# A change to a kernel

A Trainium2 kernel in Tile for eight cores. Each change is traced through the code before it is run; then its result is given, and at the end why.

## The inputs

From the reference program:

~~~python
kernel_name = 'mk_prb_d1_jaxref_r8_b42707'
_drawn_inputs = setup_float32
def setup_float32(seed: int=0):
    np.random.seed(seed)
    _w = jnp.asarray
    def _L0_attn_setup():
        import jax, jax.numpy as jnp
        import numpy as np
        B, T, D, R = (4, 256, 128, 32)
        key = jax.random.key(0)
        kx, ku = jax.random.split(key)
        x = jax.random.normal(kx, (B, T, D), dtype=jnp.float32)
        U = jax.random.normal(ku, (D, R), dtype=jnp.float32) * 0.05
        return {'x': x, 'U': U}
    _L0_attn_in = _L0_attn_setup()
    def _L0_ffn_setup():
        import jax, jax.numpy as jnp
        import numpy as np
        B, S, H = (4, 256, 128)
        E, K = (8, 2)
        I_R, I_S = (4 * H, 8 * H)
        CAP_FACTOR = 1.25
        SCALE = 1.0
        key = jax.random.key(0)
        ks = jax.random.split(key, 9)
        std = 0.02
        return {'x': jax.random.normal(ks[0], (B, S, H), jnp.float32), 'router_w': std * jax.random.normal(ks[1], (E, H), jnp.float32), 'rg': std * jax.random.normal(ks[2], (E, H, I_R), jnp.float32), 'ru': std * jax.random.normal(ks[3], (E, H, I_R), jnp.float32), 'rd': std * jax.random.normal(ks[4], (E, I_R, H), jnp.float32), 'sg': std * jax.random.normal(ks[5], (H, I_S), jnp.float32), 'su': std * jax.random.normal(ks[6], (H, I_S), jnp.float32), 'sd': std * jax.random.normal(ks[7], (I_S, H), jnp.float32)}
    _L0_ffn_in = _L0_ffn_setup()
    _d = {'L0_attn_x': _L0_attn_in['x'], 'L0_attn_U': _L0_attn_in['U'], 'L0_ffn_router_w': _L0_ffn_in['router_w'], 'L0_ffn_rg': _L0_ffn_in['rg'], 'L0_ffn_ru': _L0_ffn_in['ru'], 'L0_ffn_rd': _L0_ffn_in['rd'], 'L0_ffn_sg': _L0_ffn_in['sg'], 'L0_ffn_su': _L0_ffn_in['su'], 'L0_ffn_sd': _L0_ffn_in['sd']}
    _x0 = _d['L0_attn_x']
    _d['L0_attn_x'] = jax.random.normal(jax.random.fold_in(jax.random.key(0), 1), (4, 512, 128), dtype=_x0.dtype)
    del _x0
    return _d
def setup_float32(seed=0):
    import zlib
    import numpy as np
    out = dict(_drawn_inputs(seed))
    spreads = {}
    factors = {'L0_attn_U': 8.0,
     'L0_ffn_router_w': 8.0,
     'L0_ffn_rg': 8.0,
     'L0_ffn_ru': 8.0,
     'L0_ffn_rd': 8.0,
     'L0_ffn_sg': 6.802,
     'L0_ffn_su': 6.762,
     'L0_ffn_sd': 6.765}
    for name, (base, spread) in spreads.items():
        noise = np.random.default_rng([zlib.crc32(name.encode()), seed]).standard_normal(out[name].shape)
        drawn = base * np.exp(spread * noise) if base else spread * noise
        out[name] = jnp.asarray(drawn.astype(out[name].dtype))
    for name, factor in factors.items():
        out[name] = (out[name] * factor).astype(out[name].dtype)
    return out
def setup_inputs():
    return {k: jnp.asarray(v).astype(jnp.bfloat16) for k, v in setup_float32(0).items()}
~~~

## The kernel

This version passes the check below.

~~~python
import concourse.bass as bass
from concourse import mybir
A = mybir.AluOpType
F = mybir.ActivationFunctionType
AX = mybir.AxisListType
BF = mybir.dt.bfloat16
FH = mybir.dt.float16
FP = mybir.dt.float32
ENG = mybir.EngineType
CAP = 320
CHUNKS = [(0, 128), (128, 128), (256, 64)]
BIG = 512.0
OFFMAX = 400.0
LN_EPS = 1e-5
RMS_EPS = 1.1920928955078125e-07
NR = 137
def input_shard_spec():
    return {
        "L0_attn_x": (("core_a", "core_b"), "hbm", None),
        "L0_ffn_rg": (("core_a", "core_b", "hbm"), None, None),
        "L0_ffn_ru": (("core_a", "core_b", "hbm"), None, None),
        "L0_ffn_rd": (("core_a", "core_b", "hbm"), None, None),
    }
def kernel(tc, ins, outs):
    nc = tc.nc
    with (
        tc.sbuf_pool(name="sb", bufs=1) as sb,
        tc.psum_pool(name="ps", bufs=1) as ps,
        tc.manual_schedule(engines={ENG.PE, ENG.Activation, ENG.DVE, ENG.Pool, ENG.SP}),
    ):
        body(tc, nc, sb, ps, ins, outs)
def body(tc, nc, sb, ps, ins, outs):
    V, G, T, SC = nc.vector, nc.gpsimd, nc.tensor, nc.scalar
    x_d = ins["L0_attn_x"][:, :, :].rearrange("a (p i) h -> (a p) i h", i=2)
    out_d = outs[0][:, :, :].flatten_outer_dims().rearrange("(r p i) h -> p r (i h)", r=8, i=2)
    def S(shape, dtype, name):
        return sb.tile(shape, dtype, name=name)
    def P(shape, dtype, name, tag, bufs):
        return ps.tile(shape, dtype, name=name, tag=tag, bufs=bufs)
    x = S([128, 2, 128], BF, "x")
    nc.sync.dma_start(out=x[:], in_=x_d)
    rw = S([8, 128], BF, "rw")
    SC.dma_start(out=rw[:], in_=ins["L0_ffn_router_w"][:, :])
    sg = S([128, 1024], BF, "sg")
    nc.sync.dma_start(out=sg[:], in_=ins["L0_ffn_sg"][:, :])
    su = S([128, 1024], BF, "su")
    nc.sync.dma_start(out=su[:], in_=ins["L0_ffn_su"][:, :])
    rg = S([128, 512], BF, "rg")
    nc.sync.dma_start(out=rg[:], in_=ins["L0_ffn_rg"][:, :, :].rearrange("e h i -> h (e i)"))
    ru = S([128, 512], BF, "ru")
    nc.sync.dma_start(out=ru[:], in_=ins["L0_ffn_ru"][:, :, :].rearrange("e h i -> h (e i)"))
    rd = S([128, 4, 128], BF, "rd")
    nc.sync.dma_start(out=rd[:], in_=ins["L0_ffn_rd"][:, :, :].rearrange("e (p k) h -> p (e k) h", k=4))
    sd = S([128, 8, 128], BF, "sd")
    nc.sync.dma_start(out=sd[:], in_=ins["L0_ffn_sd"][:, :].rearrange("(p k) h -> p k h", k=8))
    u = S([128, 32], BF, "u")
    nc.sync.dma_start(out=u[:], in_=ins["L0_attn_U"][:, :])
    SC.preload_act_table(F.Silu)
    ones_b = S([128, 128], BF, "ones_b")
    V.memset(ones_b[:], 1.0)
    wz = S([128, 512], BF, "wz")
    V.memset(wz[:], 0.0)
    pid_v = V.partition_id()
    pid_t = T.partition_id()
    ident = S([128, 128], BF, "ident")
    G.affine_select(out=ident[:], in_=ones_b[:], pattern=[[-1, 128]], compare_op=A.is_equal,
                    fill=0.0, base=0, channel_multiplier=1)
    tri_i = S([128, 128], BF, "tri_i")
    G.affine_select(out=tri_i[:], in_=ones_b[:], pattern=[[1, 128]], compare_op=A.is_ge,
                    fill=0.0, base=0, channel_multiplier=-1)
    tri_s = S([128, 128], BF, "tri_s")
    G.affine_select(out=tri_s[:], in_=ones_b[:], pattern=[[1, 128]], compare_op=A.is_gt,
                    fill=0.0, base=0, channel_multiplier=-1)
    nhalf = S([128, 4], FP, "nhalf")
    G.memset(nhalf[:], -0.5)
    iota_c = S([128, 128, 16], FH, "iota_c")
    G.iota(iota_c[:], [[1, 128], [0, 16]], base=int(BIG) + 1, channel_multiplier=0,
           allow_small_or_imprecise_dtypes=True)
    rmask = S([128, 16], FP, "rmask")
    V.memset(rmask[:, 0:8], 1.0)
    V.memset(rmask[:, 8:16], 0.0)
    zero8 = S([128, 8], FP, "zero8")
    V.memset(zero8[:], 0.0)
    offs = S([128, 9], FP, "offs")
    V.memset(offs[:, 0:1], 0.0)
    nones = S([32, 34], FP, "nones")
    V.memset(nones[:], 0.0)
    V.memset(nones[:, 0:1], -1.0)
    V.memset(nones[:, 33:34], -0.5)
    kt = S([33, 512], BF, "kt")
    V.memset(kt[32:33, :], 1.0)
    qt = S([33, 256], BF, "qt")
    cidx = S([128, 3], FP, "cidx")
    identh = S([128, 128], FH, "identh")
    pwarm = P([128, 512], FP, "pwarm", "gu", 4)
    def warm(n, cols=128):
        for _ in range(n):
            T.matmul(pwarm[:, 0:cols], lhsT=ones_b[:], rhs=wz[:, 0:cols], start=True, stop=True)
    msg = S([128, 24], FP, "msg")
    msg_all = S([128, 8, 24], FP, "msg_all")
    xn = S([128, 2, NR], BF, "xn")
    xn_all = S([128, 8, 2, NR], BF, "xn_all")
    eo = [S([n, 128], BF, f"eo{k}") for k, (_, n) in enumerate(CHUNKS)]
    eo_all = [S([n, 8, 128], BF, f"eo_all{k}") for k, (_, n) in enumerate(CHUNKS)]
    fin = S([128, 256], BF, "fin")
    fin_all = S([128, 8, 256], BF, "fin_all")
    V.memset(xn[:, :, 128:129], 1.0)
    warm(4, 512)
    shared = [msg_all[:], xn_all[:]] + [t[:] for t in eo_all] + [fin_all[:]]
    with tc.collective(replica_groups=[list(range(8))], shared_outs=shared, sems=6) as cc:
        s_msg, s_xn, s_e0, s_e1, s_e2, s_fin = cc.sems
        s_e = [s_e0, s_e1, s_e2]
        pid_g = G.partition_id()
        prw = P([128, 8], BF, "prw", "b", 1)
        T.transpose(prw[:], rw[:], ident[0:8, 0:8])
        pxt = P([128, 2, 128], BF, "pxt", "sm", 2)
        for i in range(2):
            T.transpose(pxt[:, i], x[:, i], ident[:])
        xt = S([128, 2, 128], BF, "xt")
        rwt = S([128, 8], BF, "rwt")
        SC.copy(rwt[:], prw[:])
        SC.copy(xt[:], pxt[:])
        st = S([128, 2, 6], FP, "st")
        mv = S([128, 2, 2], FP, "mv")
        for i in range(2):
            V.bn_stats(st[:, i], x[:, i])
        for i in range(2):
            V.bn_aggr(mv[:, i], st[:, i])
        pv = S([128, 4], FP, "pv")
        V.tensor_scalar(pv[:, 0:2], mv[:, :, 1], LN_EPS, None, A.add)
        V.tensor_scalar(pv[:, 2:4], mv[:, :, 1], 1.0 + RMS_EPS, RMS_EPS * LN_EPS, A.mult, A.add)
        rs = S([128, 4], FP, "rs")
        G.tensor_tensor(rs[:], pv[:], nhalf[:], A.pow)
        pws = P([128, 8], FP, "pws", "b", 1)
        T.matmul(pws[:], lhsT=ones_b[:], rhs=rwt[:], start=True, stop=True)
        pl = P([128, 2, 8], FP, "pl", "a", 1)
        for i in range(2):
            T.matmul(pl[:, i], lhsT=xt[:, i], rhs=rwt[:], start=True, stop=True)
        warm(6)
        corr = S([128, 2, 8], FP, "corr")
        for i in range(2):
            V.tensor_scalar(corr[:, i], pws[:], mv[:, i, 0:1], None, A.mult)
        lg = S([128, 2, 8], FP, "lg")
        m8 = S([128, 2, 8], FP, "m8")
        V.tensor_tensor(lg[:], pl[:], corr[:], A.subtract)
        for i in range(2):
            V.max(m8[:, i], lg[:, i])
        sel = S([128, 2, 8], BF, "sel")
        V.tensor_tensor(sel[:], lg[:], m8[:, :, 1:2].to_broadcast([128, 2, 8]), A.is_ge)
        pp = P([128, 2, 8], FP, "pp", "b", 1)
        T.matmul(pp[:], lhsT=tri_i[:], rhs=sel[:, 0:1, :].to_broadcast([128, 2, 8]), start=True, stop=False)
        T.matmul(pp[:, 1], lhsT=tri_i[:], rhs=sel[:, 1], start=False, stop=False)
        T.matmul(pp[:, 0], lhsT=tri_s[:], rhs=sel[:, 1], start=False, stop=True)
        pc = P([128, 8], FP, "pc", "a", 1)
        T.matmul(pc[:], lhsT=ones_b[:], rhs=sel[:, 0], start=True, stop=False)
        T.matmul(pc[:], lhsT=ones_b[:], rhs=sel[:, 1], start=False, stop=True)
        warm(4)
        sm = S([128, 2], FP, "sm")
        V.tensor_tensor(sm[:], m8[:, :, 0], m8[:, :, 1], A.add)
        V.tensor_scalar(xn[:, 0, 0:128], x[:, 0], mv[:, 0, 0:1], rs[:, 0:1], A.subtract, A.mult)
        msg_q = msg[:, 0:16].rearrange("p (i e) -> p i e", i=2)
        V.scalar_tensor_tensor(msg_q, pp[:], BIG, sel[:], A.add, A.mult)
        SC.copy(msg[:, 16:24], pc[:])
        n_msg = cc.remote_dma_broadcast_einops(msg_all[:], msg[:], remote_sem=s_msg, repeat="R p f -> S p R f")
        zb = S([128, 2], FP, "zb")
        V.scalar_tensor_tensor(zb[:], sm[:], -0.5, rs[:, 2:4], A.mult, A.mult)
        V.tensor_scalar(xn[:, 1, 0:128], x[:, 1], mv[:, 1, 0:1], rs[:, 1:2], A.subtract, A.mult)
        th = S([128, 2, 8], FP, "th")
        for i in range(2):
            SC.activation(th[:, i], lg[:, i], F.Tanh, scale=rs[:, 2 + i:3 + i], bias=zb[:, i:i + 1])
        V.tensor_scalar(xn[:, :, 129:137], th[:], 0.5, 0.5, A.mult, A.add)
        n_xn = cc.remote_dma_broadcast_einops(xn_all[:].rearrange("p r i h -> p r (i h)"), xn[:].rearrange("p i h -> p (i h)"),
                                              remote_sem=s_xn, repeat="R p f -> S p R f")
        cc.wait_inc(s_msg, n_msg, acquire=[msg_all[:]])
        cc.wait_inc(s_xn, n_xn, acquire=[xn_all[:]])
        pxn = P([128, 2, 128], BF, "pxn", "sm", 2)
        for i in range(2):
            T.transpose(pxn[:, i], xn[:, i, 0:128], ident[:])
        xnt = S([128, 256], BF, "xnt")
        SC.copy(xnt[:], pxn[:].rearrange("p i t -> p (i t)"))
        hs = S([128, 8, 256], BF, "hs")
        sgs = S([128, 8, 256], BF, "sgs")
        pus = []
        def shared_gu(c):
            pg = P([128, 2, 256], FP, f"pg{c}", "gu", 4)
            pu = P([128, 2, 256], FP, f"pu{c}", "gu", 4)
            pus.append(pu)
            for j in range(2):
                T.matmul(pg[:, j], lhsT=sg[:, 2 * c + j::8], rhs=xnt[:], start=True, stop=True)
            for j in range(2):
                T.matmul(pu[:, j], lhsT=su[:, 2 * c + j::8], rhs=xnt[:], start=True, stop=True)
            SC.activation(sgs[:, 2 * c:2 * c + 2], pg[:], F.Silu)
            if c < 2:
                pus[c] = S([128, 2, 256], BF, f"sus{c}")
                SC.copy(pus[c][:], pu[:])
        def shared_mult(c, eng):
            eng.tensor_tensor(hs[:, 2 * c:2 * c + 2], sgs[:, 2 * c:2 * c + 2], pus[c][:], A.mult)
        shared_gu(0)
        shared_gu(1)
        V.tensor_tensor_scan(offs[:, 1:9], msg_all[:, :, bass.ds(pid_v + 16, 1)].rearrange("p r o -> p (r o)"),
                             zero8[:], 0.0, A.add, A.add)
        sc = S([128, 3, 16], FH, "sc")
        sc0 = sc[:, 0].rearrange("p (r i) -> p r i", i=2)
        for i in range(2):
            V.scalar_tensor_tensor(
                sc0[:, :, i], offs[:, 0:8], OFFMAX,
                msg_all[:, :, bass.ds(pid_v + 8 * i, 1)].rearrange("p r o -> p (r o)"), A.min, A.add)
        oh = [S([128, n, 16], BF, f"oh{k}") for k, (_, n) in enumerate(CHUNKS)]
        def onehot(k, h):
            n = CHUNKS[k][1]
            a, b = 8 * h, 8 * h + 8
            V.tensor_tensor(oh[k][:, :, a:b], iota_c[:, 0:n, a:b],
                            sc[:, k, a:b].unsqueeze(1).to_broadcast([128, n, 8]), A.is_equal)
        onehot(0, 0)
        for k in range(1, 3):
            V.tensor_scalar(sc[:, k], sc[:, 0], -float(CHUNKS[k][0]), None, A.add)
        onehot(0, 1)
        onehot(1, 0)
        onehot(1, 1)
        onehot(2, 0)
        onehot(2, 1)
        G.tensor_copy(identh[:], ident[:])
        G.iota(cidx[:], [[128, 3]], base=int(BIG) + 1, channel_multiplier=1,
               allow_small_or_imprecise_dtypes=True)
        own = S([128, 8, 8], FP, "own")
        G.tensor_tensor(own[:], msg_all[:, :, 16:24].rearrange("p r e -> p e r"),
                        rmask[:, bass.ds(8 - pid_g, 8)].unsqueeze(1).to_broadcast([128, 8, 8]), A.mult)
        offo = S([128, 8], FP, "offo")
        V.tensor_reduce(offo[:], own[:], AX.X, A.add)
        gpos = S([128, 2, 8], FH, "gpos")
        V.scalar_tensor_tensor(gpos[:], offo[:].unsqueeze(1).to_broadcast([128, 2, 8]), OFFMAX, msg_q, A.min, A.add)
        shared_mult(0, G)
        shared_mult(1, G)
        xg = [S([n, 128], BF, f"xg{k}") for k, (_, n) in enumerate(CHUNKS)]
        xgt = [S([128, n], BF, f"xgt{k}") for k, (_, n) in enumerate(CHUNKS)]
        eg = [S([128, 4, n], BF, f"eg{k}") for k, (_, n) in enumerate(CHUNKS)]
        eh = [S([128, 4, n], BF, f"eh{k}") for k, (_, n) in enumerate(CHUNKS)]
        wv = S([128, 3], FP, "wv")
        pe, peu = [None] * 3, [None] * 3
        def gather(k):
            n = CHUNKS[k][1]
            pxg = P([n, NR], FP, f"pxg{k}", "sm", 2)
            for t in range(16):
                T.matmul(pxg[:], lhsT=oh[k][:, :, t], rhs=xn_all[:, t // 2, t % 2, :], start=(t == 0), stop=(t == 15))
            SC.copy(xg[k][:], pxg[:, 0:128])
            V.tensor_copy(wv[0:n, k:k + 1], pxg[:, bass.ds(pid_v + 129, 1)])
        def gate_up(k):
            n = CHUNKS[k][1]
            pxgt = P([128, n], BF, f"pxgt{k}", "sm", 2)
            T.transpose(pxgt[:], xg[k][:], ident[0:n, 0:n])
            V.tensor_copy(xgt[k][:], pxgt[:])
            peg = P([128, 4, n], FP, f"peg{k}", "gu", 4)
            peu[k] = P([128, 4, n], FP, f"peu{k}", "gu", 4)
            for j in range(4):
                T.matmul(peg[:, j], lhsT=rg[:, j::4], rhs=xgt[k][:], start=True, stop=True)
            for j in range(4):
                T.matmul(peu[k][:, j], lhsT=ru[:, j::4], rhs=xgt[k][:], start=True, stop=True)
            SC.activation(eg[k][:], peg[:], F.Silu)
        def down(k):
            n = CHUNKS[k][1]
            V.tensor_tensor(eh[k][:], eg[k][:], peu[k][:], A.mult)
            pe[k] = P([n, 128], FP, f"pe{k}", "sm", 2)
            for j in range(4):
                T.matmul(pe[k][:], lhsT=eh[k][:, j], rhs=rd[:, j], start=(j == 0), stop=(j == 3))
        def send(k):
            n = CHUNKS[k][1]
            SC.activation(eo[k][:], pe[k][:], F.Copy, scale=wv[0:n, k:k + 1])
            n_e = cc.remote_dma_broadcast_einops(eo_all[k][:], eo[k][:], remote_sem=s_e[k], repeat="R p f -> S p R f")
            cc.wait_inc(s_e[k], n_e, acquire=[eo_all[k][:]])
        gather(0)
        gather(1)
        gate_up(0)
        gather(2)
        gate_up(1)
        down(0)
        send(0)
        gate_up(2)
        down(1)
        send(1)
        down(2)
        send(2)
        shared_gu(2)
        shared_mult(2, V)
        shared_gu(3)
        shared_mult(3, V)
        posb = S([128, 2, 8, 128], FH, "posb")
        for i in range(2):
            for half in range(2):
                pb = P([128, 4, 128], FP, f"pb{i}{half}", "gu", 4)
                for j in range(4):
                    e = half * 4 + j
                    T.matmul(pb[:, j], lhsT=gpos[:, i, e:e + 1].to_broadcast([128, 128]), rhs=identh[:], start=True, stop=True)
                SC.copy(posb[:, i, half * 4:half * 4 + 4], pb[:])
        gk = []
        for k, (c0, n) in enumerate(CHUNKS):
            g = S([n, 2, 8, 128], BF, f"g{k}")
            V.tensor_scalar(g[:].rearrange("p i e t -> p (i e t)"), posb[0:n].rearrange("p i e t -> p (i e t)"),
                            cidx[0:n, k:k + 1], None, A.is_equal)
            gk.append(g)
        kb = (pid_t // 2) * 2
        pkx = P([128, 512], BF, "pkx", "sm", 2)
        for j in range(4):
            T.transpose(pkx[:, j * 128:(j + 1) * 128],
                        xn_all[:, bass.ds(kb + j // 2, 1), j % 2, 0:128].rearrange("p r h -> p (r h)"), ident[:])
        xkt = S([128, 512], BF, "xkt")
        SC.copy(xkt[:], pkx[:])
        py = P([32, 512], FP, "py", "sm", 2)
        T.matmul(py[:], lhsT=u[:], rhs=xkt[:], start=True, stop=True)
        SC.copy(kt[0:32], py[:])
        pqy = P([32, 256], FP, "pqy", "sm", 2)
        T.matmul(pqy[:], lhsT=u[:], rhs=xnt[:], start=True, stop=True)
        SC.copy(qt[0:32], pqy[:])
        ysq = S([32, 768], FP, "ysq")
        G.tensor_tensor(ysq[:, 512:768], qt[0:32], qt[0:32], A.mult)
        G.tensor_tensor(ysq[:, 0:512], kt[0:32], kt[0:32], A.mult)
        pnq = P([33, 256], FP, "pnq", "sm", 2)
        T.matmul(pnq[:], lhsT=nones[:, 1:34], rhs=ysq[:, 512:768], start=True, stop=True)
        V.tensor_copy(qt[32:33, :], pnq[32:33, :])
        pnj = P([128, 4], FP, "pnj", "sm", 2)
        for j in range(4):
            T.matmul(pnj[:, j:j + 1], lhsT=ysq[:, j * 128:(j + 1) * 128], rhs=nones[:, 0:1], start=True, stop=True)
        nj = S([128, 4], FP, "nj")
        V.tensor_copy(nj[:], pnj[:])
        pr = S([128, 4, 256], BF, "pr")
        for c in range(2):
            psc = P([128, 2, 256], FP, f"psc{c}", "gu", 4)
            for j in range(2):
                kk = 2 * c + j
                T.matmul(psc[:, j], lhsT=kt[:, kk * 128:(kk + 1) * 128], rhs=qt[:], start=True, stop=True)
                SC.activation(pr[:, kk], psc[:, j], F.Exp, scale=2.0, bias=nj[:, kk:kk + 1])
        base = S([128, 2, 128], FP, "base")
        rinv = S([128, 2], FP, "rinv")
        for i in range(2):
            pav = P([128, 129], FP, f"pav{i}", "sm", 2)
            for j in range(4):
                T.matmul(pav[:], lhsT=pr[:, j, i * 128:(i + 1) * 128],
                         rhs=xn_all[:, bass.ds(kb + j // 2, 1), j % 2, 0:129].rearrange("p r h -> p (r h)"),
                         start=(j == 0), stop=(j == 3))
            V.reciprocal(rinv[:, i:i + 1], pav[:, 128:129])
            V.scalar_tensor_tensor(base[:, i], pav[:, 0:128], rinv[:, i:i + 1], x[:, i], A.mult, A.add)
        po = [P([128, 128], FP, "po0", "a", 1), P([128, 128], FP, "po1", "b", 1)]
        for i in range(2):
            for k in range(8):
                T.matmul(po[i][:], lhsT=hs[:, k, i * 128:(i + 1) * 128], rhs=sd[:, k], start=(k == 0), stop=False)
        for k, (c0, n) in enumerate(CHUNKS):
            for i in range(2):
                for e in range(8):
                    T.matmul(po[i][:], lhsT=gk[k][:, i, e], rhs=eo_all[k][:, e], start=False, stop=(k == 2 and e == 7))
        for i in range(2):
            V.tensor_tensor(fin[:, i * 128:(i + 1) * 128], base[:, i], po[i][:], A.add)
        n_f = cc.remote_dma_broadcast_einops(fin_all[:], fin[:], remote_sem=s_fin, repeat="R p f -> S p R f")
        cc.wait_inc(s_fin, n_f, acquire=[fin_all[:]])
    nc.sync.dma_start(out=out_d, in_=fin_all[:])
~~~

## The check

Each version is built for the chip and then run in the instruction-level simulator with its race detector on. The run must end, and the outputs must be finite and agree with the reference within bounds. A version can fail by a data race, a semaphore race, a deadlock, NaN or inf, wrong values, a read of memory that it has not written, or a refusal by the build. The simulator fills memory that was never written with NaN and refuses most reads of bytes that still belong to an earlier tile. Tile gives a tile its slot at its first write; tiles of one tag take their slots in the order in which the code first writes them, while other ready work may be reordered; a deadlock over slots is found when the kernel is built. The race detector takes semaphore waits and drains, with what follows from them, as order. Queue order serves between TensorE's matmuls and transposes, except in the row-tile case below; on another engine it does not order a compute instruction's write after an earlier compute instruction's read, whatever the distance. It also counts as data races, when nothing orders them, two engines on one PSUM bank and 32-partition quadrant, reads included; two matmuls from different row tiles of one tiling mode into one bank and quadrant; and two Pool instructions in which different Q7 cores both read or both write the same 16 partitions, the cores being counted from each operand's start partition. A wait on an engine's compute instruction covers its earlier compute instructions. Most reads of SBUF or PSUM bytes last written under another tensor's name are refused, padding included.

## Change 1, to the kernel above

~~~diff
--- before.py
+++ after.py
@@ -13,7 +13,7 @@
 OFFMAX = 400.0
 LN_EPS = 1e-5
 RMS_EPS = 1.1920928955078125e-07
-NR = 137
+NR = 130
 def input_shard_spec():
     return {
         "L0_attn_x": (("core_a", "core_b"), "hbm", None),
@@ -53,15 +53,14 @@
     nc.sync.dma_start(out=rd[:], in_=ins["L0_ffn_rd"][:, :, :].rearrange("e (p k) h -> p (e k) h", k=4))
     sd = S([128, 8, 128], BF, "sd")
     nc.sync.dma_start(out=sd[:], in_=ins["L0_ffn_sd"][:, :].rearrange("(p k) h -> p k h", k=8))
-    u = S([128, 32], BF, "u")
-    nc.sync.dma_start(out=u[:], in_=ins["L0_attn_U"][:, :])
+    u = S([128, 128], BF, "u")
+    SC.dma_start(out=u[:, 0:32], in_=ins["L0_attn_U"][:, :])
     SC.preload_act_table(F.Silu)
     ones_b = S([128, 128], BF, "ones_b")
     V.memset(ones_b[:], 1.0)
     wz = S([128, 512], BF, "wz")
     V.memset(wz[:], 0.0)
     pid_v = V.partition_id()
-    pid_t = T.partition_id()
     ident = S([128, 128], BF, "ident")
     G.affine_select(out=ident[:], in_=ones_b[:], pattern=[[-1, 128]], compare_op=A.is_equal,
                     fill=0.0, base=0, channel_multiplier=1)
@@ -83,43 +82,53 @@
     V.memset(zero8[:], 0.0)
     offs = S([128, 9], FP, "offs")
     V.memset(offs[:, 0:1], 0.0)
-    nones = S([32, 34], FP, "nones")
+    nones = S([32, 128], FP, "nones")
     V.memset(nones[:], 0.0)
-    V.memset(nones[:, 0:1], -1.0)
-    V.memset(nones[:, 33:34], -0.5)
-    kt = S([33, 512], BF, "kt")
-    V.memset(kt[32:33, :], 1.0)
-    qt = S([33, 256], BF, "qt")
+    for c in (32, 64, 96):
+        V.memset(nones[:, c:c + 1], -0.5)
+    kq = S([128, 256], BF, "kq")
+    qt = S([97, 256], BF, "qt")
     cidx = S([128, 3], FP, "cidx")
     identh = S([128, 128], FH, "identh")
-    pwarm = P([128, 512], FP, "pwarm", "gu", 4)
-    def warm(n, cols=128):
+    pwarm = P([128, 512], FP, "pwarm", "b", 1)
+    def warm(n, cols=128, tile=None):
         for _ in range(n):
-            T.matmul(pwarm[:, 0:cols], lhsT=ones_b[:], rhs=wz[:, 0:cols], start=True, stop=True)
+            T.matmul((pwarm if tile is None else tile)[:, 0:cols], lhsT=ones_b[:], rhs=wz[:, 0:cols], start=True, stop=True)
     msg = S([128, 24], FP, "msg")
     msg_all = S([128, 8, 24], FP, "msg_all")
     xn = S([128, 2, NR], BF, "xn")
     xn_all = S([128, 8, 2, NR], BF, "xn_all")
+    w = S([128, 16], BF, "w")
+    w_all = S([128, 8, 16], BF, "w_all")
+    kq_all = S([128, 8, 256], BF, "kq_all")
     eo = [S([n, 128], BF, f"eo{k}") for k, (_, n) in enumerate(CHUNKS)]
     eo_all = [S([n, 8, 128], BF, f"eo_all{k}") for k, (_, n) in enumerate(CHUNKS)]
     fin = S([128, 256], BF, "fin")
     fin_all = S([128, 8, 256], BF, "fin_all")
-    V.memset(xn[:, :, 128:129], 1.0)
-    warm(4, 512)
-    shared = [msg_all[:], xn_all[:]] + [t[:] for t in eo_all] + [fin_all[:]]
-    with tc.collective(replica_groups=[list(range(8))], shared_outs=shared, sems=6) as cc:
-        s_msg, s_xn, s_e0, s_e1, s_e2, s_fin = cc.sems
+    V.memset(xn[:, :, 128:130], 1.0)
+    V.memset(u[:, 32:128], 0.0)
+    V.memset(qt[:], 0.0)
+    V.memset(qt[64:65, :], 1.0)
+    V.memset(qt[96:97, :], 1.0)
+    warm(3, 512)
+    shared = [msg_all[:], xn_all[:], w_all[:], kq_all[:]] + [t[:] for t in eo_all] + [fin_all[:]]
+    with tc.collective(replica_groups=[list(range(8))], shared_outs=shared, sems=8) as cc:
+        s_msg, s_xn, s_w, s_kq, s_e0, s_e1, s_e2, s_fin = cc.sems
         s_e = [s_e0, s_e1, s_e2]
         pid_g = G.partition_id()
-        prw = P([128, 8], BF, "prw", "b", 1)
+        def bcast(dst, src, sem):
+            n = cc.remote_dma_broadcast_einops(dst, src, remote_sem=sem, repeat="R p f -> S p R f")
+            cc.wait_inc(sem, n, acquire=[dst])
+        pxt = P([128, 2, 128], BF, "pxt", "sm", 2)
+        for i in range(2):
+            T.transpose(pxt[:, i], x[:, i], ident[:])
+        prw = P([128, 8], BF, "prw", "sm", 2)
         T.transpose(prw[:], rw[:], ident[0:8, 0:8])
-        pxt = P([128, 2, 128], BF, "pxt", "sm", 2)
-        for i in range(2):
-            T.transpose(pxt[:, i], x[:, i], ident[:])
         xt = S([128, 2, 128], BF, "xt")
         rwt = S([128, 8], BF, "rwt")
+        SC.copy(xt[:], pxt[:])
         SC.copy(rwt[:], prw[:])
-        SC.copy(xt[:], pxt[:])
+        warm(3)
         st = S([128, 2, 6], FP, "st")
         mv = S([128, 2, 2], FP, "mv")
         for i in range(2):
@@ -131,12 +140,13 @@
         V.tensor_scalar(pv[:, 2:4], mv[:, :, 1], 1.0 + RMS_EPS, RMS_EPS * LN_EPS, A.mult, A.add)
         rs = S([128, 4], FP, "rs")
         G.tensor_tensor(rs[:], pv[:], nhalf[:], A.pow)
-        pws = P([128, 8], FP, "pws", "b", 1)
+        pws = P([128, 8], FP, "pws", "sm", 2)
         T.matmul(pws[:], lhsT=ones_b[:], rhs=rwt[:], start=True, stop=True)
         pl = P([128, 2, 8], FP, "pl", "a", 1)
         for i in range(2):
             T.matmul(pl[:, i], lhsT=xt[:, i], rhs=rwt[:], start=True, stop=True)
-        warm(6)
+        pid_t = T.partition_id()
+        warm(4)
         corr = S([128, 2, 8], FP, "corr")
         for i in range(2):
             V.tensor_scalar(corr[:, i], pws[:], mv[:, i, 0:1], None, A.mult)
@@ -147,187 +157,205 @@
             V.max(m8[:, i], lg[:, i])
         sel = S([128, 2, 8], BF, "sel")
         V.tensor_tensor(sel[:], lg[:], m8[:, :, 1:2].to_broadcast([128, 2, 8]), A.is_ge)
-        pp = P([128, 2, 8], FP, "pp", "b", 1)
+        pp = P([128, 2, 8], FP, "pp", "sm", 2)
         T.matmul(pp[:], lhsT=tri_i[:], rhs=sel[:, 0:1, :].to_broadcast([128, 2, 8]), start=True, stop=False)
         T.matmul(pp[:, 1], lhsT=tri_i[:], rhs=sel[:, 1], start=False, stop=False)
         T.matmul(pp[:, 0], lhsT=tri_s[:], rhs=sel[:, 1], start=False, stop=True)
         pc = P([128, 8], FP, "pc", "a", 1)
         T.matmul(pc[:], lhsT=ones_b[:], rhs=sel[:, 0], start=True, stop=False)
         T.matmul(pc[:], lhsT=ones_b[:], rhs=sel[:, 1], start=False, stop=True)
-        warm(4)
-        sm = S([128, 2], FP, "sm")
-        V.tensor_tensor(sm[:], m8[:, :, 0], m8[:, :, 1], A.add)
+        warm(2)
         V.tensor_scalar(xn[:, 0, 0:128], x[:, 0], mv[:, 0, 0:1], rs[:, 0:1], A.subtract, A.mult)
         msg_q = msg[:, 0:16].rearrange("p (i e) -> p i e", i=2)
         V.scalar_tensor_tensor(msg_q, pp[:], BIG, sel[:], A.add, A.mult)
         SC.copy(msg[:, 16:24], pc[:])
-        n_msg = cc.remote_dma_broadcast_einops(msg_all[:], msg[:], remote_sem=s_msg, repeat="R p f -> S p R f")
+        bcast(msg_all[:], msg[:], s_msg)
+        V.tensor_scalar(xn[:, 1, 0:128], x[:, 1], mv[:, 1, 0:1], rs[:, 1:2], A.subtract, A.mult)
+        bcast(xn_all[:].rearrange("p r i h -> p r (i h)"), xn[:].rearrange("p i h -> p (i h)"), s_xn)
+        G.tensor_copy(identh[:], ident[:])
+        G.iota(cidx[:], [[128, 3]], base=int(BIG) + 1, channel_multiplier=1,
+               allow_small_or_imprecise_dtypes=True)
+        sm = S([128, 2], FP, "sm")
         zb = S([128, 2], FP, "zb")
+        V.tensor_tensor(sm[:], m8[:, :, 0], m8[:, :, 1], A.add)
         V.scalar_tensor_tensor(zb[:], sm[:], -0.5, rs[:, 2:4], A.mult, A.mult)
-        V.tensor_scalar(xn[:, 1, 0:128], x[:, 1], mv[:, 1, 0:1], rs[:, 1:2], A.subtract, A.mult)
-        th = S([128, 2, 8], FP, "th")
-        for i in range(2):
-            SC.activation(th[:, i], lg[:, i], F.Tanh, scale=rs[:, 2 + i:3 + i], bias=zb[:, i:i + 1])
-        V.tensor_scalar(xn[:, :, 129:137], th[:], 0.5, 0.5, A.mult, A.add)
-        n_xn = cc.remote_dma_broadcast_einops(xn_all[:].rearrange("p r i h -> p r (i h)"), xn[:].rearrange("p i h -> p (i h)"),
-                                              remote_sem=s_xn, repeat="R p f -> S p R f")
-        cc.wait_inc(s_msg, n_msg, acquire=[msg_all[:]])
-        cc.wait_inc(s_xn, n_xn, acquire=[xn_all[:]])
         pxn = P([128, 2, 128], BF, "pxn", "sm", 2)
         for i in range(2):
             T.transpose(pxn[:, i], xn[:, i, 0:128], ident[:])
+        warm(3)
         xnt = S([128, 256], BF, "xnt")
         SC.copy(xnt[:], pxn[:].rearrange("p i t -> p (i t)"))
+        th = S([128, 2, 8], FP, "th")
+        for i in range(2):
+            SC.activation(th[:, i], lg[:, i], F.Tanh, scale=rs[:, 2 + i:3 + i], bias=zb[:, i:i + 1])
+        V.tensor_scalar(w[:], th[:].rearrange("p i e -> p (i e)"), 0.5, 0.5, A.mult, A.add)
+        bcast(w_all[:], w[:], s_w)
         hs = S([128, 8, 256], BF, "hs")
         sgs = S([128, 8, 256], BF, "sgs")
-        pus = []
-        def shared_gu(c):
+        pus, pgs = [], []
+        def shared_mm(c):
             pg = P([128, 2, 256], FP, f"pg{c}", "gu", 4)
             pu = P([128, 2, 256], FP, f"pu{c}", "gu", 4)
+            pgs.append(pg)
             pus.append(pu)
             for j in range(2):
                 T.matmul(pg[:, j], lhsT=sg[:, 2 * c + j::8], rhs=xnt[:], start=True, stop=True)
             for j in range(2):
                 T.matmul(pu[:, j], lhsT=su[:, 2 * c + j::8], rhs=xnt[:], start=True, stop=True)
-            SC.activation(sgs[:, 2 * c:2 * c + 2], pg[:], F.Silu)
+        def shared_silu(c):
+            SC.activation(sgs[:, 2 * c:2 * c + 2], pgs[c][:], F.Silu)
             if c < 2:
-                pus[c] = S([128, 2, 256], BF, f"sus{c}")
-                SC.copy(pus[c][:], pu[:])
+                sus = S([128, 2, 256], BF, f"sus{c}")
+                SC.copy(sus[:], pus[c][:])
+                pus[c] = sus
         def shared_mult(c, eng):
             eng.tensor_tensor(hs[:, 2 * c:2 * c + 2], sgs[:, 2 * c:2 * c + 2], pus[c][:], A.mult)
-        shared_gu(0)
-        shared_gu(1)
+        py = P([128, 256], FP, "py", "a", 1)
+        T.matmul(py[:], lhsT=u[:], rhs=xnt[:], start=True, stop=True)
+        shared_mm(0)
+        SC.copy(kq[0:32], py[0:32])
+        shared_silu(0)
+        ysq = S([32, 256], FP, "ysq")
+        G.tensor_tensor(ysq[:], kq[0:32], kq[0:32], A.mult)
+        shared_mm(1)
+        pn = P([128, 256], FP, "pn", "a", 1)
+        T.matmul(pn[:], lhsT=u[:], rhs=xnt[:], start=True, stop=False)
+        T.matmul(pn[:], lhsT=nones[:], rhs=ysq[:], start=False, stop=True)
+        shared_silu(1)
+        SC.copy(kq[32:64], pn[32:64])
+        SC.copy(kq[64:128], pn[64:128])
+        G.tensor_copy(qt[0:33], kq[0:33])
+        G.memset(kq[32:33, :], 1.0)
         V.tensor_tensor_scan(offs[:, 1:9], msg_all[:, :, bass.ds(pid_v + 16, 1)].rearrange("p r o -> p (r o)"),
                              zero8[:], 0.0, A.add, A.add)
         sc = S([128, 3, 16], FH, "sc")
-        sc0 = sc[:, 0].rearrange("p (r i) -> p r i", i=2)
-        for i in range(2):
-            V.scalar_tensor_tensor(
-                sc0[:, :, i], offs[:, 0:8], OFFMAX,
-                msg_all[:, :, bass.ds(pid_v + 8 * i, 1)].rearrange("p r o -> p (r o)"), A.min, A.add)
+        V.scalar_tensor_tensor(
+            sc[:, 0].rearrange("p (r i) -> p r i", i=2), offs[:, 0:8].unsqueeze(2).to_broadcast([128, 8, 2]), OFFMAX,
+            msg_all[:, :, 0:16].rearrange("p r (i e) -> p r i e", i=2)[:, :, :, bass.ds(pid_v, 1)].rearrange("p r i o -> p r (i o)"),
+            A.min, A.add)
         oh = [S([128, n, 16], BF, f"oh{k}") for k, (_, n) in enumerate(CHUNKS)]
-        def onehot(k, h):
-            n = CHUNKS[k][1]
-            a, b = 8 * h, 8 * h + 8
-            V.tensor_tensor(oh[k][:, :, a:b], iota_c[:, 0:n, a:b],
-                            sc[:, k, a:b].unsqueeze(1).to_broadcast([128, n, 8]), A.is_equal)
+        def onehot(k, h, eng=V, m=8):
+            n = CHUNKS[k][1]
+            a, b = m * h, m * h + m
+            eng.tensor_tensor(oh[k][:, :, a:b], iota_c[:, 0:n, a:b],
+                              sc[:, k, a:b].unsqueeze(1).to_broadcast([128, n, m]), A.is_equal)
         onehot(0, 0)
-        for k in range(1, 3):
-            V.tensor_scalar(sc[:, k], sc[:, 0], -float(CHUNKS[k][0]), None, A.add)
+        V.tensor_scalar(sc[:, 2], sc[:, 0], -float(CHUNKS[2][0]), None, A.add)
+        V.tensor_scalar(sc[:, 1], sc[:, 0], -float(CHUNKS[1][0]), None, A.add)
         onehot(0, 1)
         onehot(1, 0)
         onehot(1, 1)
-        onehot(2, 0)
-        onehot(2, 1)
-        G.tensor_copy(identh[:], ident[:])
-        G.iota(cidx[:], [[128, 3]], base=int(BIG) + 1, channel_multiplier=1,
-               allow_small_or_imprecise_dtypes=True)
         own = S([128, 8, 8], FP, "own")
         G.tensor_tensor(own[:], msg_all[:, :, 16:24].rearrange("p r e -> p e r"),
                         rmask[:, bass.ds(8 - pid_g, 8)].unsqueeze(1).to_broadcast([128, 8, 8]), A.mult)
+        V.tensor_tensor(kq[96:97, :], pn[96:97, :], kq[96:97, :], A.subtract)
+        bcast(kq_all[:], kq[:], s_kq)
+        onehot(2, 0, V, 16)
         offo = S([128, 8], FP, "offo")
         V.tensor_reduce(offo[:], own[:], AX.X, A.add)
         gpos = S([128, 2, 8], FH, "gpos")
         V.scalar_tensor_tensor(gpos[:], offo[:].unsqueeze(1).to_broadcast([128, 2, 8]), OFFMAX, msg_q, A.min, A.add)
         shared_mult(0, G)
         shared_mult(1, G)
-        xg = [S([n, 128], BF, f"xg{k}") for k, (_, n) in enumerate(CHUNKS)]
         xgt = [S([128, n], BF, f"xgt{k}") for k, (_, n) in enumerate(CHUNKS)]
         eg = [S([128, 4, n], BF, f"eg{k}") for k, (_, n) in enumerate(CHUNKS)]
         eh = [S([128, 4, n], BF, f"eh{k}") for k, (_, n) in enumerate(CHUNKS)]
         wv = S([128, 3], FP, "wv")
-        pe, peu = [None] * 3, [None] * 3
+        pe, peg, peu = [None] * 3, [None] * 3, [None] * 3
+        posb = S([128, 2, 8, 128], FH, "posb")
+        gk = []
         def gather(k):
             n = CHUNKS[k][1]
-            pxg = P([n, NR], FP, f"pxg{k}", "sm", 2)
+            pxg = P([128, n], FP, f"pxg{k}", "sm", 2)
             for t in range(16):
-                T.matmul(pxg[:], lhsT=oh[k][:, :, t], rhs=xn_all[:, t // 2, t % 2, :], start=(t == 0), stop=(t == 15))
-            SC.copy(xg[k][:], pxg[:, 0:128])
-            V.tensor_copy(wv[0:n, k:k + 1], pxg[:, bass.ds(pid_v + 129, 1)])
+                T.matmul(pxg[:], lhsT=xn_all[:, t // 2, t % 2, 0:128], rhs=oh[k][:, :, t], start=(t == 0), stop=(t == 15))
+            SC.copy(xgt[k][:], pxg[:])
         def gate_up(k):
             n = CHUNKS[k][1]
-            pxgt = P([128, n], BF, f"pxgt{k}", "sm", 2)
-            T.transpose(pxgt[:], xg[k][:], ident[0:n, 0:n])
-            V.tensor_copy(xgt[k][:], pxgt[:])
-            peg = P([128, 4, n], FP, f"peg{k}", "gu", 4)
+            peg[k] = P([128, 4, n], FP, f"peg{k}", "gu", 4)
             peu[k] = P([128, 4, n], FP, f"peu{k}", "gu", 4)
             for j in range(4):
-                T.matmul(peg[:, j], lhsT=rg[:, j::4], rhs=xgt[k][:], start=True, stop=True)
+                T.matmul(peg[k][:, j], lhsT=rg[:, j::4], rhs=xgt[k][:], start=True, stop=True)
             for j in range(4):
                 T.matmul(peu[k][:, j], lhsT=ru[:, j::4], rhs=xgt[k][:], start=True, stop=True)
-            SC.activation(eg[k][:], peg[:], F.Silu)
+        def silu_mult(k):
+            SC.activation(eg[k][:], peg[k][:], F.Silu)
+            V.tensor_tensor(eh[k][:], eg[k][:], peu[k][:], A.mult)
+        def weights(k):
+            n = CHUNKS[k][1]
+            pw = P([n, 8], FP, f"pw{k}", "sm", 2)
+            for t in range(16):
+                T.matmul(pw[:], lhsT=oh[k][:, :, t], rhs=w_all[:, t // 2, (t % 2) * 8:(t % 2) * 8 + 8], start=(t == 0), stop=(t == 15))
+            V.tensor_copy(wv[0:n, k:k + 1], pw[:, bass.ds(pid_v, 1)])
         def down(k):
             n = CHUNKS[k][1]
-            V.tensor_tensor(eh[k][:], eg[k][:], peu[k][:], A.mult)
             pe[k] = P([n, 128], FP, f"pe{k}", "sm", 2)
             for j in range(4):
                 T.matmul(pe[k][:], lhsT=eh[k][:, j], rhs=rd[:, j], start=(j == 0), stop=(j == 3))
         def send(k):
             n = CHUNKS[k][1]
-            SC.activation(eo[k][:], pe[k][:], F.Copy, scale=wv[0:n, k:k + 1])
-            n_e = cc.remote_dma_broadcast_einops(eo_all[k][:], eo[k][:], remote_sem=s_e[k], repeat="R p f -> S p R f")
-            cc.wait_inc(s_e[k], n_e, acquire=[eo_all[k][:]])
+            V.tensor_scalar(eo[k][:], pe[k][:], wv[0:n, k:k + 1], None, A.mult)
+            bcast(eo_all[k][:], eo[k][:], s_e[k])
+        def pos_bcast(i, half, tag):
+            pb = P([128, 4, 128], FP, f"pb{i}{half}", tag, 1)
+            for j in range(4):
+                e = half * 4 + j
+                T.matmul(pb[:, j], lhsT=gpos[:, i, e:e + 1].to_broadcast([128, 128]), rhs=identh[:], start=True, stop=True)
+            SC.copy(posb[:, i, half * 4:half * 4 + 4], pb[:])
+        def combine_onehot(k):
+            n = CHUNKS[k][1]
+            g = S([n, 2, 8, 128], BF, f"g{k}")
+            V.tensor_scalar(g[:].rearrange("p i e t -> p (i e t)"), posb[0:n].rearrange("p i e t -> p (i e t)"),
+                            cidx[0:n, k:k + 1], None, A.is_equal)
+            gk.append(g)
         gather(0)
         gather(1)
         gate_up(0)
+        silu_mult(0)
+        pos_bcast(0, 0, "a")
+        pos_bcast(0, 1, "b")
+        weights(0)
         gather(2)
         gate_up(1)
         down(0)
         send(0)
+        silu_mult(1)
+        weights(1)
+        pos_bcast(1, 0, "a")
+        pos_bcast(1, 1, "b")
         gate_up(2)
         down(1)
         send(1)
+        silu_mult(2)
+        weights(2)
         down(2)
         send(2)
-        shared_gu(2)
+        combine_onehot(0)
+        kb = (pid_t // 2) * 2
+        shared_mm(2)
+        shared_silu(2)
         shared_mult(2, V)
-        shared_gu(3)
+        shared_mm(3)
+        shared_silu(3)
         shared_mult(3, V)
-        posb = S([128, 2, 8, 128], FH, "posb")
-        for i in range(2):
-            for half in range(2):
-                pb = P([128, 4, 128], FP, f"pb{i}{half}", "gu", 4)
-                for j in range(4):
-                    e = half * 4 + j
-                    T.matmul(pb[:, j], lhsT=gpos[:, i, e:e + 1].to_broadcast([128, 128]), rhs=identh[:], start=True, stop=True)
-                SC.copy(posb[:, i, half * 4:half * 4 + 4], pb[:])
-        gk = []
-        for k, (c0, n) in enumerate(CHUNKS):
-            g = S([n, 2, 8, 128], BF, f"g{k}")
-            V.tensor_scalar(g[:].rearrange("p i e t -> p (i e t)"), posb[0:n].rearrange("p i e t -> p (i e t)"),
-                            cidx[0:n, k:k + 1], None, A.is_equal)
-            gk.append(g)
-        kb = (pid_t // 2) * 2
-        pkx = P([128, 512], BF, "pkx", "sm", 2)
-        for j in range(4):
-            T.transpose(pkx[:, j * 128:(j + 1) * 128],
-                        xn_all[:, bass.ds(kb + j // 2, 1), j % 2, 0:128].rearrange("p r h -> p (r h)"), ident[:])
-        xkt = S([128, 512], BF, "xkt")
-        SC.copy(xkt[:], pkx[:])
-        py = P([32, 512], FP, "py", "sm", 2)
-        T.matmul(py[:], lhsT=u[:], rhs=xkt[:], start=True, stop=True)
-        SC.copy(kt[0:32], py[:])
-        pqy = P([32, 256], FP, "pqy", "sm", 2)
-        T.matmul(pqy[:], lhsT=u[:], rhs=xnt[:], start=True, stop=True)
-        SC.copy(qt[0:32], pqy[:])
-        ysq = S([32, 768], FP, "ysq")
-        G.tensor_tensor(ysq[:, 512:768], qt[0:32], qt[0:32], A.mult)
-        G.tensor_tensor(ysq[:, 0:512], kt[0:32], kt[0:32], A.mult)
-        pnq = P([33, 256], FP, "pnq", "sm", 2)
-        T.matmul(pnq[:], lhsT=nones[:, 1:34], rhs=ysq[:, 512:768], start=True, stop=True)
-        V.tensor_copy(qt[32:33, :], pnq[32:33, :])
-        pnj = P([128, 4], FP, "pnj", "sm", 2)
-        for j in range(4):
-            T.matmul(pnj[:, j:j + 1], lhsT=ysq[:, j * 128:(j + 1) * 128], rhs=nones[:, 0:1], start=True, stop=True)
-        nj = S([128, 4], FP, "nj")
-        V.tensor_copy(nj[:], pnj[:])
         pr = S([128, 4, 256], BF, "pr")
         for c in range(2):
             psc = P([128, 2, 256], FP, f"psc{c}", "gu", 4)
             for j in range(2):
-                kk = 2 * c + j
-                T.matmul(psc[:, j], lhsT=kt[:, kk * 128:(kk + 1) * 128], rhs=qt[:], start=True, stop=True)
-                SC.activation(pr[:, kk], psc[:, j], F.Exp, scale=2.0, bias=nj[:, kk:kk + 1])
+                T.matmul(psc[:, j], lhsT=kq_all[0:97, bass.ds(kb + c, 1), j * 128:(j + 1) * 128].rearrange("p r t -> p (r t)"),
+                         rhs=qt[:], start=True, stop=True)
+            SC.activation(pr[:, 2 * c:2 * c + 2], psc[:], F.Exp, scale=2.0)
+        combine_onehot(1)
+        combine_onehot(2)
+        po = [P([128, 128], FP, "po0", "a", 1), P([128, 128], FP, "po1", "b", 1)]
+        for i in range(2):
+            for k in range(8):
+                T.matmul(po[i][:], lhsT=hs[:, k, i * 128:(i + 1) * 128], rhs=sd[:, k], start=(k == 0), stop=False)
+        def combine(k):
+            for i in range(2):
+                for e in range(8):
+                    T.matmul(po[i][:], lhsT=gk[k][:, i, e], rhs=eo_all[k][:, e], start=False, stop=(k == 2 and e == 7))
+        combine(0)
         base = S([128, 2, 128], FP, "base")
         rinv = S([128, 2], FP, "rinv")
         for i in range(2):
@@ -338,16 +366,9 @@
                          start=(j == 0), stop=(j == 3))
             V.reciprocal(rinv[:, i:i + 1], pav[:, 128:129])
             V.scalar_tensor_tensor(base[:, i], pav[:, 0:128], rinv[:, i:i + 1], x[:, i], A.mult, A.add)
-        po = [P([128, 128], FP, "po0", "a", 1), P([128, 128], FP, "po1", "b", 1)]
-        for i in range(2):
-            for k in range(8):
-                T.matmul(po[i][:], lhsT=hs[:, k, i * 128:(i + 1) * 128], rhs=sd[:, k], start=(k == 0), stop=False)
-        for k, (c0, n) in enumerate(CHUNKS):
-            for i in range(2):
-                for e in range(8):
-                    T.matmul(po[i][:], lhsT=gk[k][:, i, e], rhs=eo_all[k][:, e], start=False, stop=(k == 2 and e == 7))
+        combine(1)
+        combine(2)
         for i in range(2):
             V.tensor_tensor(fin[:, i * 128:(i + 1) * 128], base[:, i], po[i][:], A.add)
-        n_f = cc.remote_dma_broadcast_einops(fin_all[:], fin[:], remote_sem=s_fin, repeat="R p f -> S p R f")
-        cc.wait_inc(s_fin, n_f, acquire=[fin_all[:]])
+        bcast(fin_all[:], fin[:], s_fin)
     nc.sync.dma_start(out=out_d, in_=fin_all[:])
~~~

### Trace

1. The hunks, in order.
- `NR` goes from 137 to 130, so `xn` and `xn_all` shrink.
- `u` becomes [128,128], loaded into columns 0:32 from the Activation queue. `pid_t` moves.
- `nones` becomes [32,128]. `kt` becomes `kq` [128,256], and `qt` becomes [97,256].
- `pwarm` moves to tag "b". `w`, `w_all`, `kq_all` are new, and semaphores go from 6 to 8.
- `prw`, `pws`, `pp` move from "b" to "sm". `bcast` joins send and wait.
- Router weights travel in `w`. `py` and `pn` use tag "a". Pool gains a `qt` copy and a one-row `kq` memset.
- `sc` is built in one instruction; `onehot(2,...)` takes 16 columns.
- `gather` yields the transpose directly, and `weights(k)` is new.
- `pos_bcast` uses "a" and "b"; scores read `kq_all`; the combine is split.

2. PSUM tags: gu 4 + sm 2 + a 1 + b 1 = 8 banks. Does any slot wait on a release that comes later in the code?
- The "sm" order is pxt, prw, pws, pp, pxn, pxg0, pxg1, pw0, pxg2, pe0, pw1, pe1, pw2, pe2, pav0, pav1. Each takes the slot of the tile two before. pws needs `SC.copy(xt[:], pxt[:])`, pe0 needs the `wv` copy of weights(0), pe1 needs pe0's read in send(0), and pav1 needs pe2's read in send(2). All stand earlier.
- The "gu" order is pg0, pu0, pg1, pu1, peg0, peu0, peg1, peu1, peg2, peu2, pg2, pu2, pg3, pu3, psc0, psc1. peg0 needs silu(0), pg2 needs silu of chunk 1, and psc1 needs `shared_mult(2, V)` or `shared_silu(3)`. All are earlier.
- Tag "a" runs pl, pc, py, pn, pb00, pb10, po0; tag "b" runs pwarm, pb01, pb11, po1. The last `warm` stands before pb01. No cycle results.

3. Is `kq` fully written before its broadcast? Rows 0:32 come from py, 32:64 and 64:128 from pn. u's columns 32:128 are zero by `V.memset(u[:, 32:128], 0.0)`, so pn rows 32, 64, 96 hold -0.5·sum(y²) through `nones`, and the remaining rows above 32 are zero. V then sets row 96 to pn minus its bf16 rounding, and row 32 becomes 1.0. All 128 rows are finite.

4. Are the scores right? `qt` rows 0:32 are y, row 32 is the query's norm term, and rows 64 and 96 are 1.0; the rest are zero. The K=97 product gives q·k - |q|²/2 + hi + lo. Doubled, that is minus the squared distance, with a rounding offset per query that the division by the ones column removes. In `kq_all[0:97, bass.ds(kb + c, 1), ...]`, block c covers keys of rank kb+c, matching `pr[:, 2c+j]` against `xn_all[kb + j // 2, j % 2]` in pav. Values hold.

5. Two readers of pn: SC reads pn[64:128] and V reads pn[96:97], both in quadrant 3. V also reads `kq[96:97]`, which that SC copy wrote, so V waits for it. V takes one PSUM input and one SBUF input, which the Trainium skill's PSUM page allows. The accumulation opens with u at `start=True` and closes with `nones` at K=32; the tiling modes differ from K=128, as with K=64 against K=128 in `po`, and TensorE completes in order.

6. Routing indices. In `sc`, r·2+i pairs `offs[r]` with message column 8i+pid: t=0 is r0,i0; t=7 is r3,i1; t=15 is r7,i1. `weights` reads `w_all[:, t // 2, (t % 2) * 8 ...]`, the same order. `onehot(2, 0, V, 16)` covers a=0 to b=16. The gather's output [128,n] has the hidden dimension on partitions, which is what gate_up consumes. `xn[:, :, 128:130]` is all written by memset.

7. Broadcast pairing: eight semaphores serve eight exchanges, one each: msg, xn, w, kq, three eo, fin. Each wait takes its own count, and every core sends before it waits, in the same order. No increment is shared.

8. New Pool instructions. In queue order: `G.tensor_tensor(ysq[:], kq[0:32], ...)`, `G.tensor_copy(qt[0:33], kq[0:33])`, `G.memset(kq[32:33, :], 1.0)`, then `G.tensor_tensor(own[:], ...)`. Every other Pool operand starts at partition 0. The memset starts at 32 and has one partition, so, counting from the operand's start, Q7 core 0 writes partition 32. In the copy, partition 32 is row 32 from start 0, written in `qt` by core 2. Does something order copy and memset? The memset overwrites row 32 of `kq`, which the copy reads, so Tile has a write-after-read dependency, and a wait on the copy covers it.

9. Does something order memset and `own`? `own` covers 128 partitions from 0, so core 2 writes partitions 32 to 47, among them partition 32, which core 0 writes in the memset. The check counts two Pool instructions in which different cores both write the same 16 partitions; it names partitions, not bytes. `own` reads `msg_all` (ordered by s_msg), `rmask` (an early V memset) and the register of `pid_g`; it writes a fresh tile. None of these is `kq` or depends on the memset. The consumer of the memset is `bcast(kq_all[:], kq[:], s_kq)`, which stands after `own`. The Trainium skill's GPSIMD page says consecutive Pool instructions are no barrier between the cores: a core starts the next instruction as soon as its own share ends. Core 2 has no share in the memset and can enter `own` while core 0 still writes row 32. No line supplies a wait here.

10. Remaining places. `u`'s DMA and memset touch disjoint columns. `identh` and `cidx` are written well before `pos_bcast` and `combine_onehot`. `po0` and `po1` sit in separate banks, so `combine(0)` before pav disturbs nothing. `V.tensor_scalar(eo[k][:], pe[k][:], wv[0:n, ...])` has an fp32 per-partition scalar written earlier by weights(k).

11. Weighing: values, slots, semaphores and coverage hold. One fault stands: the pair `G.memset(kq[32:33, :], 1.0)` and `own`, with cores 0 and 2 writing the partitions 32 to 47 group without a wait, on every schedule since the Pool order is fixed. The doubt is whether the detector asks for overlapping bytes too; its wording does not. The forecast is a data race.

Verdict before the run: it fails with a data race (chance of passing: 33 in 100).

### Result

The version passed the check.

## Why change 1 passed

A near version was refused by the build:

~~~text
AssertionError: tensor_tensor on nc.gpsimd: is_equal with in0 dt.float16, in1 dt.float16 and out dt.bfloat16 has no Pool-engine datapath: with a floating-point out the Pool engine runs only pow, or add, subtract and mult on floating-point inputs (neuron-cc: NCC_IBIR766 "the Pool engine only supports pow/add/subtract/mult for float TensorTensor", or NCC_IXCG966 / NCC_IXCG083 when in0 is a 32- or 64-bit integer); use nc.vector.tensor_tensor
~~~

From that version to this one:

~~~diff
--- before.py
+++ after.py
@@ -212,5 +212,5 @@
             eng.tensor_tensor(hs[:, 2 * c:2 * c + 2], sgs[:, 2 * c:2 * c + 2], pus[c][:], A.mult)
         py = P([128, 256], FP, "py", "a", 1)
-        T.matmul(py[:], lhsT=u[:], rhs=xnt[:], start=True, stop=False)
+        T.matmul(py[:], lhsT=u[:], rhs=xnt[:], start=True, stop=True)
         shared_mm(0)
         SC.copy(kq[0:32], py[0:32])
@@ -219,7 +219,10 @@
         G.tensor_tensor(ysq[:], kq[0:32], kq[0:32], A.mult)
         shared_mm(1)
-        T.matmul(py[:], lhsT=nones[:], rhs=ysq[:], start=False, stop=True)
+        pn = P([128, 256], FP, "pn", "a", 1)
+        T.matmul(pn[:], lhsT=u[:], rhs=xnt[:], start=True, stop=False)
+        T.matmul(pn[:], lhsT=nones[:], rhs=ysq[:], start=False, stop=True)
         shared_silu(1)
-        SC.copy(kq[:], py[:])
+        SC.copy(kq[32:64], pn[32:64])
+        SC.copy(kq[64:128], pn[64:128])
         G.tensor_copy(qt[0:33], kq[0:33])
         G.memset(kq[32:33, :], 1.0)
@@ -246,7 +249,7 @@
         G.tensor_tensor(own[:], msg_all[:, :, 16:24].rearrange("p r e -> p e r"),
                         rmask[:, bass.ds(8 - pid_g, 8)].unsqueeze(1).to_broadcast([128, 8, 8]), A.mult)
-        V.tensor_tensor(kq[96:97, :], py[96:97, :], kq[96:97, :], A.subtract)
+        V.tensor_tensor(kq[96:97, :], pn[96:97, :], kq[96:97, :], A.subtract)
         bcast(kq_all[:], kq[:], s_kq)
-        onehot(2, 0, G, 16)
+        onehot(2, 0, V, 16)
         offo = S([128, 8], FP, "offo")
         V.tensor_reduce(offo[:], own[:], AX.X, A.add)
~~~

The result follows from several lines, and the near version ties one of them down: `onehot(2, 0, V, 16)`. Change 1 gave `onehot` an `eng` parameter, so the one-hot comparison can be moved to Pool. The near version did that with `onehot(2, 0, G, 16)`. The message names `is_equal` with float16 inputs and a bfloat16 output, which are the dtypes of `iota_c`, `sc` and `oh`. With a floating-point output a Pool `tensor_tensor` runs only pow, or add, subtract and mult on floating-point inputs. That rule comes from the message. With V the comparison runs on the Vector engine, and the Pool `tensor_tensor` calls left are `A.pow` and `A.mult`.

The near version also kept the norm terms in `py` as a group closed after `SC.copy(kq[0:32], py[0:32])`. The passing version closes `py` and opens `pn`. The build stopped at the Pool operand, so that older form was not run to a result.

For the rest, the trace's slot order, index order, full coverage of `kq` and one semaphore per exchange hold. `cc.wait_inc` holds no engine here; later accesses to the acquired buffer wait for the count.

The trace in hindsight. The forecast was wrong at step 9, on `G.memset(kq[32:33, :], 1.0)` followed by `G.tensor_tensor(own[:], ...)`. It rested on two points: that a shared group of 16 partitions suffices, as the check words it, although the outputs are different tensors with no common byte, and that no wait stands between them because the source shows no data dependency. The pass rules out a reported race. Whether Tile adds a wait there or the detector also asks for common bytes is not shown, so the run does not say which of the two points failed. Step 11 repeats the fault. The core counting itself was right, and the pass settles nothing about the chip for this pair.

Step 6 checked only the columns of `onehot(2, 0, V, 16)`, not the engine passed as `eng`; the legality of the operation there was never tested. Reading the operation and dtypes against the engine would have closed it. Step 1 says that `sc` is built in one instruction; only `sc[:, 0]` is, and two `V.tensor_scalar` calls still write `sc[:, 1]` and `sc[:, 2]`. Step 7 says that every core sends before it waits, but `cc.wait_inc` executes nothing, so that is no order at run time. The other steps recount correctly.

To carry over. When a helper takes the engine as a parameter, check the operation and dtypes at each call against that engine; Pool's `tensor_tensor` refuses `is_equal` with a floating-point output. Before forecasting a Pool core race, remember that a source without a data dependency does not prove that the built kernel has no wait there.
